# A change to a kernel

A Trainium2 kernel in Tile for eight cores. Each change is traced through the code before it is run; then its result is given, and at the end why.

## The inputs

From the reference program:

~~~python
kernel_name = 'mk_conv_preact_d2_conv_nchw256_d11418'
~~~

The reference program's inputs, by name, type and shape, before any split over the cores:

~~~text
x: bfloat16 [16, 256, 128, 128]
L0_conv_w1: bfloat16 [256, 256]
L0_conv_b1: bfloat16 [256]
L0_conv_w2: bfloat16 [256, 256]
L0_conv_b2: bfloat16 [256]
L1_conv_attn_w1: bfloat16 [64, 256]
L1_conv_attn_w2: bfloat16 [256, 64]
L1_conv_refine_w: bfloat16 [256, 1, 3, 3]
L1_conv_refine_b: bfloat16 [256]
~~~

## The kernel

This version passes the check below.

~~~python
import numpy as np
import concourse.bass as bass
from concourse import mybir
from concourse.libnrt import get_dma_mask_from_physical, ArmIdentity
F32 = mybir.dt.float32
BF16 = mybir.dt.bfloat16
ACT = mybir.ActivationFunctionType
OP = mybir.AluOpType
ENG = mybir.EngineType
NB = 16
NLAND = 4
NCR = 8
EPS = 1e-5
def input_shard_spec():
    return {}
def _arms(n=128):
    return {int(ArmIdentity(k, n=n).logical): ArmIdentity(k, n=n).pa for k in range(n)}
class Plan:
    HOP = 0.15
    def __init__(self, slots):
        self.tasks, self.slots = [], slots
    def add(self, name, eng, dur, fn, deps=(), prio=0, take=None, give=None):
        t = dict(name=name, eng=eng, dur=dur, fn=fn, prio=prio, take=take, give=give, n=len(self.tasks))
        t["deps"] = [d if isinstance(d, tuple) else (d, 0.0) for d in deps if d is not None]
        self.tasks.append(t)
        return t
    def order(self):
        free = {}
        slots = {k: [0.0] * n for k, n in self.slots.items()}
        users = {}
        for t in self.tasks:
            if t["give"] is not None:
                users[t["give"]["n"]] = users.get(t["give"]["n"], 0) + 1
        waiting = {t["n"]: len(t["deps"]) for t in self.tasks}
        after = {}
        for t in self.tasks:
            for d, _ in t["deps"]:
                after.setdefault(d["n"], []).append(t)
        ready = [t for t in self.tasks if not waiting[t["n"]]]
        out, last = [], {}
        while ready:
            best = None
            for t in ready:
                at = free.get(t["eng"], 0.0)
                for d, lat in t["deps"]:
                    hop = 0.0 if d["eng"] == t["eng"] else self.HOP
                    at = max(at, d["end"] + lat + hop)
                if t["take"]:
                    if not slots[t["take"]]:
                        continue
                    at = max(at, min(slots[t["take"]]) + self.HOP)
                key = (at, t["prio"], t["n"])
                if best is None or key < best[0]:
                    best = (key, t)
            assert best, [t["name"] for t in ready]
            (at, _, _), t = best
            ready.remove(t)
            t["start"], t["end"] = at, at + t["dur"]
            free[t["eng"]] = t["end"]
            if t["take"]:
                s = slots[t["take"]]
                s.remove(min(s))
            if t["give"] is not None:
                n = t["give"]["n"]
                users[n] -= 1
                last[n] = max(last.get(n, 0.0), t["end"])
                if not users[n]:
                    slots[t["give"]["take"]].append(last[n])
            out.append(t)
            for w in after.get(t["n"], ()):
                waiting[w["n"]] -= 1
                if not waiting[w["n"]]:
                    ready.append(w)
        assert len(out) == len(self.tasks), [t["name"] for t in self.tasks if "end" not in t][:8]
        out.sort(key=lambda t: (t["start"], t["n"]))
        return out
def kernel(tc, ins, outs):
    nc = tc.nc
    x, out = ins["x"], outs[0]
    xv = x.rearrange("b (h p) r w -> b p h r w", p=128)
    ov = out.rearrange(
        "b (h a i c) (k j r) w -> b h a j c k i (r w)", h=2, a=2, i=2, c=32, k=8, j=4, r=4
    )
    pid = nc.sync.partition_id()
    P = 128
    pidx = np.arange(P)
    table = np.concatenate(
        [
            (pidx[:, None] // 8 == pidx[None, :] // 8) / 8.0,
            (pidx[:, None] % 32 == pidx[None, :] % 32) / 64.0,
            (pidx[:, None] % 32 == pidx[None, :] % 32) * 1.0,
            (pidx[:, None] // 8 == pidx[None, :] // 8) / (8.0 * 16384),
            np.eye(P),
            (pidx[:, None] % 32 == np.arange(32)[None, :]) * 1.0,
            (pidx[:, None] // 32 == np.arange(4)[None, :]) * 1.0,
        ],
        axis=1,
    ).astype(np.float32)
    ktab = nc.inline_tensor(table, name="ktab")
    edge = np.ones((8, P, 4), np.float32)
    edge[0, :, 0] = 0
    edge[7, :, 1] = 0
    edge[:, :, 2:4] = 1 - edge[:, :, 0:2]
    etab = nc.inline_tensor(edge, name="etab")
    phys = _arms()
    with (
        tc.sbuf_pool(name="const", bufs=1) as cp,
        tc.sbuf_pool(name="xin", bufs=3) as xp,
        tc.sbuf_pool(name="work", bufs=1) as wp,
        tc.sbuf_pool(name="small", bufs=2) as sp,
        tc.psum_pool(name="mm", bufs=3) as mp,
        tc.psum_pool(name="ps", bufs=2) as pp,
    ):
        nc.scalar.preload_act_table_set("natural_log_exp_and_others")
        kt = cp.tile([P, table.shape[1]], F32, name="kt")
        et = cp.tile([P, 4], F32, name="et")
        w1n = cp.tile([P, 2, 256], BF16, name="w1n")
        w2n = cp.tile([P, 2, 256], BF16, name="w2n")
        a1n = cp.tile([64, 256], BF16, name="a1n")
        a2n = cp.tile([P, 2, 64], BF16, name="a2n")
        bb = cp.tile([P, 2, 2], BF16, name="bb")
        rw = cp.tile([P, 2, 9], BF16, name="rw")
        xt = {}
        def load(b):
            t = xp.tile([P, 2, 18, 128], BF16, name="xt")
            xt[b] = t
            nc.sync.dma_start(out=t[:, :, 1:17, :], in_=xv[b, :, :, bass.ds(pid * 16, 16), :])
            nc.sync.dma_start(out=t[:, :, 0:1, :], in_=xv[b, :, :, bass.ds((pid * 16 + 127) % 128, 1), :])
            nc.sync.dma_start(out=t[:, :, 17:18, :], in_=xv[b, :, :, bass.ds((pid * 16 + 16) % 128, 1), :])
        load(0)
        nc.scalar.dma_start(out=kt[:], in_=ktab[:, :])
        nc.scalar.dma_start(out=w1n[:], in_=ins["L0_conv_w1"].rearrange("(o p) i -> p o i", p=P))
        nc.scalar.dma_start(out=w2n[:], in_=ins["L0_conv_w2"].rearrange("(o p) i -> p o i", p=P))
        nc.scalar.dma_start(out=bb[:, 0, :], in_=ins["L0_conv_b1"].rearrange("(o p) -> p o", p=P))
        nc.scalar.dma_start(out=bb[:, 1, :], in_=ins["L0_conv_b2"].rearrange("(o p) -> p o", p=P))
        nc.scalar.dma_start(out=rw[:], in_=ins["L1_conv_refine_w"].rearrange("(h p) a u v -> p h (a u v)", p=P))
        nc.scalar.dma_start(out=a1n[:], in_=ins["L1_conv_attn_w1"][:, :])
        nc.scalar.dma_start(out=a2n[:], in_=ins["L1_conv_attn_w2"].rearrange("(o p) i -> p o i", p=P))
        nc.sync.dma_start(out=et[:], in_=etab[bass.ds(pid, 1)].rearrange("a p f -> (a p) f"))
        G, M64, M, GN = (kt[:, 128 * n : 128 * n + 128] for n in range(4))
        I128, D32, K4 = kt[:, 512:640], kt[:, 640:672], kt[:, 672:676]
        idb = cp.tile([P, P], BF16, name="idb")
        d32 = cp.tile([P, 32], BF16, name="d32")
        nc.vector.tensor_copy(idb[:], I128)
        nc.vector.tensor_copy(d32[:], D32)
        w1T = cp.tile([P, 2, 256], BF16, name="w1T")
        w2T = cp.tile([P, 2, 256], BF16, name="w2T")
        a1T = cp.tile([P, 2, 64], F32, name="a1T")
        a2T = cp.tile([64, 2, 128], F32, name="a2T")
        for wn, wT in ((w1n, w1T), (w2n, w2T)):
            for kh in range(2):
                ps = pp.tile([P, 512], F32, name="sm")
                for oh in range(2):
                    nc.tensor.matmul(
                        ps[:, oh * 128 : oh * 128 + 128],
                        lhsT=wn[:, oh, kh * 128 : kh * 128 + 128],
                        rhs=idb[:],
                        start=True,
                        stop=True,
                    )
                nc.vector.tensor_copy(wT[:, kh, :], ps[:, 0:256])
        ps = pp.tile([P, 512], F32, name="sm")
        for kh in range(2):
            nc.tensor.matmul(ps[:, kh * 64 : kh * 64 + 64], lhsT=a1n[:, kh * 128 : kh * 128 + 128], rhs=idb[0:64, 0:64], start=True, stop=True)
        nc.vector.tensor_copy(a1T[:].rearrange("p a b -> p (a b)"), ps[:, 0:128])
        ps = pp.tile([P, 512], F32, name="sm")
        for oh in range(2):
            nc.tensor.matmul(ps[0:64, oh * 128 : oh * 128 + 128], lhsT=a2n[:, oh, :], rhs=idb[:], start=True, stop=True)
        nc.vector.tensor_copy(a2T[:].rearrange("p a b -> p (a b)"), ps[0:64, 0:256])
        wd = cp.tile([P, 2, 9, 32], BF16, name="wd")
        rwf = cp.tile([P, 2, 9], F32, name="rwf")
        nc.vector.tensor_copy(rwf[:], rw[:])
        for h in range(2):
            for t in range(9):
                nc.vector.tensor_scalar(wd[:, h, t, :], d32[:], rwf[:, h, t : t + 1], None, op0=OP.mult)
        bf = cp.tile([P, 2, 2], F32, name="bf")
        nc.vector.tensor_copy(bf[:], bb[:])
        zeros = cp.tile([P, 36], F32, name="zeros")
        nc.vector.memset(zeros[:], 0.0)
        FS = [6, 8, 8, 64]
        exch = [[cp.tile([P, 8, FS[s]], F32, name=f"ex{s}_{q}") for q in range(2)] for s in range(4)]
        own = [[cp.tile([P, FS[s]], F32, name=f"own{s}_{q}") for q in range(2)] for s in range(4)]
        for q in range(2):
            nc.vector.memset(own[0][q][:], 1.0)
        land = [cp.tile([P, 8, 2, 512], BF16, name=f"land{q}") for q in range(NLAND)]
        crx = [cp.tile([1, 8, 1], F32, name=f"crx{q}") for q in range(NCR)]
        cro = [cp.tile([1, 1], F32, name=f"cro{q}") for q in range(NCR)]
        outs_shared = [e[:] for s in exch for e in s] + [t[:] for t in land] + [t[:] for t in crx]
        order = tc.manual_schedule(engines={ENG.PE, ENG.DVE, ENG.Activation, ENG.Pool, ENG.SP})
        with (
            tc.collective(replica_groups=[list(range(8))], shared_outs=outs_shared, sems=8 + NLAND + NCR) as cc,
            order,
        ):
            landsem = cc.sems[8 : 8 + NLAND]
            credsem = cc.sems[8 + NLAND :]
            V, G_, A_ = nc.vector, nc.gpsimd, nc.scalar
            plan = Plan({"mm": 3, "sm": 2})
            EXCH, XY = 7.0, mybir.AxisListType.XY
            S = {}
            T = {}
            def exchange(s, b):
                q = b % 2
                sem = cc.sems[2 * s + q]
                inc = cc.remote_dma_broadcast_einops(
                    exch[s][q][:], own[s][q][:], remote_sem=sem, repeat="R p f -> S p R f"
                )
                cc.wait_inc(sem, inc, acquire=[exch[s][q][:]])
            def small(b, name, w):
                S[name, b] = sp.tile([P] + list(w), F32, name=name)
                return S[name, b]
            def rsqrt(dst, src):
                A_.activation(dst, src, ACT.Ln)
                A_.activation(dst, dst, ACT.Exp, scale=-0.5)
            def psum(pool, key):
                if pool == "mm":
                    S[key] = mp.tile([P, 2, 512], F32, name="mm")
                else:
                    S[key] = pp.tile([P, 512], F32, name="sm")
                return S[key]
            def task(key, eng, dur, fn, deps=(), lag=0.0, **kw):
                b = key[1]
                def go():
                    with nc.named_scope(f"{key[0][0].upper()}{b}"):
                        fn()
                deps = [d if isinstance(d[-1], float) else (d, 0.0) for d in deps if d is not None]
                deps = [(T[d], lat) for d, lat in deps if d[1] >= 0]
                if "give" in kw:
                    kw["give"] = T[kw["give"]]
                T[key] = plan.add(key, eng, dur, go, deps, prio=b + lag, **kw)
            def stage_a(b):
                t = xt
                for h in range(2):
                    for n in range(4):
                        def f(h=h, n=n):
                            if (h, n) == (0, 0):
                                S["st", b] = sp.tile([P, 2, 4, 6], F32, name="st0")
                            V.bn_stats(S["st", b][:, h, n, :], xt[b][:, h, 1 + 4 * n : 5 + 4 * n, :].rearrange("p r w -> p (r w)"))
                        task(("a_bn", b, h, n), "DVE", 0.6, f, [(("ld", b), 6.0)])
                    def f(h=h):
                        V.bn_aggr(own[0][b % 2][:, 3 * h + 1 : 3 * h + 3], S["st", b][:, h].rearrange("p a b -> p (a b)"))
                    task(("a_ag", b, h), "DVE", 0.1, f, [(("a_bn", b, h, 3), 0.15), ("c_1", b - 2)])
                task(("a_x", b), "Pool", 0.1, lambda: exchange(0, b), [("a_ag", b, 0), ("a_ag", b, 1)])
            def fold_tasks(b, st, wT, scale, mean, bias, first, sc_task, prev_conv):
                def f_ml():
                    ml = S["ml" + st, b] = sp.tile([P, 2, 2], BF16, name="ml" + st)
                    G_.tensor_copy(ml[:, :, 0], mean())
                    G_.tensor_tensor(ml[:, :, 1], mean(), ml[:, :, 0], op=OP.subtract)
                task((st + "_ml", b), "Pool", 0.3, f_ml, [first])
                def f_ws():
                    ws = S["ws" + st, b] = sp.tile([P, 2, 256], BF16, name="ws" + st, bufs=1)
                    for kh in range(2):
                        V.tensor_scalar(ws[:, kh, :], wT[:, kh, :], scale()[:, kh : kh + 1], None, op0=OP.mult)
                task((st + "_ws", b), "DVE", 0.3, f_ws, [sc_task] + prev_conv, lag=-0.5)
                def f_bp():
                    ps = psum("sm", ("bp" + st, b))
                    ws, ml = S["ws" + st, b], S["ml" + st, b]
                    for oh in range(2):
                        for kh in range(2):
                            nc.tensor.matmul(
                                ps[:, 2 * oh : 2 * oh + 2],
                                lhsT=ws[:, kh, oh * 128 : oh * 128 + 128],
                                rhs=ml[:, kh, :],
                                start=(kh == 0),
                                stop=(kh == 1),
                            )
                task((st + "_bp", b), "PE", 0.25, f_bp, [(st + "_ws", b), (st + "_ml", b)], lag=-0.5, take="sm")
                def f_bs():
                    bs = small(b, "bs" + st, [2])
                    pv = S["bp" + st, b][:, 0:4].rearrange("p (o l) -> p o l", l=2)
                    V.tensor_tensor(bs[:], bias, pv[:, :, 0], op=OP.subtract)
                    V.tensor_tensor(bs[:], bs[:], pv[:, :, 1], op=OP.subtract)
                task((st + "_bs", b), "DVE", 0.2, f_bs, [(st + "_bp", b)], lag=-0.5, give=(st + "_bp", b))
            def conv_unit(b, st, src, oh, u):
                def f():
                    ps = psum("mm", ("mm" + st, b, oh, u))
                    ws = S["ws" + st, b]
                    for kh in range(2):
                        for q in range(2):
                            r0 = 1 + 8 * u + 4 * q
                            nc.tensor.matmul(
                                ps[:, q, :],
                                lhsT=ws[:, kh, oh * 128 : oh * 128 + 128],
                                rhs=src()[:, kh, r0 : r0 + 4, :],
                                start=(kh == 0),
                                stop=(kh == 1),
                            )
                return f
            def conv_halo(b, st, src, oh):
                def f():
                    ps = psum("sm", ("sm" + st, b, oh))
                    ws = S["ws" + st, b]
                    for kh in range(2):
                        nc.tensor.matmul(
                            ps[:, 0:256],
                            lhsT=ws[:, kh, oh * 128 : oh * 128 + 128],
                            rhs=src()[:, kh, 0:18:17, :],
                            start=(kh == 0),
                            stop=(kh == 1),
                        )
                return f
            def stage_b(b):
                def f1():
                    mv = S["mv", b] = sp.tile([P, 2, 2], F32, name="mv0", bufs=4)
                    for h in range(2):
                        V.bn_aggr(mv[:, h, :], exch[0][b % 2][:, :, 3 * h : 3 * h + 3])
                    mean, var = mv[:, :, 0], mv[:, :, 1]
                    e4 = small(b, "e40", [4])
                    V.tensor_copy(e4[:, 0:2], mean)
                    V.tensor_tensor(e4[:, 2:4], mean, mean, op=OP.mult)
                    V.tensor_tensor(e4[:, 2:4], e4[:, 2:4], var, op=OP.add)
                task(("b_1", b), "DVE", 0.7, f1, [(("a_x", b), EXCH)], lag=-0.5)
                def f2():
                    ps = psum("sm", ("bg", b))
                    nc.tensor.matmul(ps[:, 0:4], lhsT=G, rhs=S["e40", b][:], start=True, stop=True)
                task(("b_2", b), "PE", 0.1, f2, [("b_1", b)], lag=-0.5, take="sm")
                def f3():
                    g4 = small(b, "g40", [4])
                    V.tensor_copy(g4[:], S["bg", b][:, 0:4])
                    sq = small(b, "sq0", [2])
                    V.tensor_tensor(sq[:], g4[:, 0:2], g4[:, 0:2], op=OP.mult)
                    V.tensor_tensor(sq[:], g4[:, 2:4], sq[:], op=OP.subtract)
                    sc = small(b, "sc0", [2])
                    V.tensor_scalar(sc[:], sq[:], EPS, EPS * EPS, op0=OP.mult, op1=OP.add)
                    V.tensor_tensor(sc[:], sc[:], S["mv", b][:, :, 1], op=OP.add)
                task(("b_3", b), "DVE", 0.7, f3, [("b_2", b)], lag=-0.5, give=("b_2", b))
                task(("b_4", b), "ACT", 0.4, lambda: rsqrt(S["sc0", b][:], S["sc0", b][:]), [("b_3", b)], lag=-0.5)
                fold_tasks(
                    b, "b", w1T, lambda: S["sc0", b], lambda: S["mv", b][:, :, 0], bf[:, 0, :], ("b_1", b), ("b_4", b),
                    [("b_pe", b - 1, 1, 1), ("b_hp", b - 1, 1)],
                )
                for oh in range(2):
                    for u in range(2):
                        free = [("c_pe", b - 2, 1, 1), ("c_hp", b - 2, 1)]
                        task(("b_pe", b, oh, u), "PE", 1.06, conv_unit(b, "b", lambda: xt[b], oh, u), [("b_bp", b)] + free, take="mm")
                        def f(oh=oh, u=u):
                            if (oh, u) == (0, 0):
                                S["ht", b] = wp.tile([P, 2, 18, 128], BF16, name="ht", bufs=2)
                            n = 2 * oh + u
                            A_.activation(
                                S["ht", b][:, oh, 1 + 8 * u : 9 + 8 * u, :].rearrange("p r w -> p (r w)"),
                                S["mmb", b, oh, u][:].rearrange("p a b -> p (a b)"),
                                ACT.Relu,
                                bias=S["bsb", b][:, oh : oh + 1],
                                accum_out=own[1][b % 2][:, n : n + 1],
                            )
                        task(("b_ev", b, oh, u), "ACT", 1.12, f, [("b_pe", b, oh, u), ("b_bs", b)] + free, give=("b_pe", b, oh, u))
                        def f(oh=oh, u=u):
                            n = 2 * oh + u
                            d = S["ht", b][:, oh, 1 + 8 * u : 9 + 8 * u, :].rearrange("p r w -> p (r w)")
                            jk = wp.tile([P, 1024], BF16, name="junk")
                            V.scalar_tensor_tensor(
                                jk[:], d, 1.0, d, op0=OP.mult, op1=OP.mult, accum_out=own[1][b % 2][:, 4 + n : 5 + n]
                            )
                        task(("b_sq", b, oh, u), "DVE", 1.15, f, [("b_ev", b, oh, u), ("d_1", b - 2)])
                    task(("b_hp", b, oh), "PE", 0.28, conv_halo(b, "b", lambda: xt[b], oh), [("b_bp", b), ("c_hp", b - 2, 1), ("b_pe", b, oh, 1)], lag=0.1, take="sm")
                    def f(oh=oh):
                        pv = S["smb", b, oh][:, 0:256].rearrange("p (r w) -> p r w", r=2)
                        A_.activation(S["ht", b][:, oh, 0:18:17, :], pv, ACT.Relu, bias=S["bsb", b][:, oh : oh + 1])
                    task(("b_he", b, oh), "ACT", 0.37, f, [("b_hp", b, oh), ("b_bs", b), ("b_ev", b, 0, 0)], lag=0.1, give=("b_hp", b, oh))
                task(("b_x", b), "Pool", 0.1, lambda: exchange(1, b), [("b_sq", b, oh, u) for oh in range(2) for u in range(2)])
            def gather_sums(s, b, name):
                rd = small(b, name, [2, 2])
                v = exch[s][b % 2][:].rearrange("p k (s o u) -> p (s o) k u", s=2, u=2)
                V.tensor_reduce(rd[:].rearrange("p a b -> p (a b)"), v, axis=XY, op=OP.add)
                return rd
            def stage_c(b):
                def f1():
                    rd = gather_sums(1, b, "rd1")
                    mv = small(b, "mv1", [2, 2])
                    V.tensor_scalar(mv[:], rd[:], 1.0 / 16384, None, op0=OP.mult)
                    sc = small(b, "sc1", [2])
                    V.tensor_tensor(sc[:], mv[:, 0, :], mv[:, 0, :], op=OP.mult)
                    V.tensor_tensor(sc[:], mv[:, 1, :], sc[:], op=OP.subtract)
                    V.tensor_scalar(sc[:], sc[:], 0.0, EPS, op0=OP.max, op1=OP.add)
                task(("c_1", b), "DVE", 0.7, f1, [(("b_x", b), EXCH)], lag=-0.5)
                task(("c_2", b), "ACT", 0.4, lambda: rsqrt(S["sc1", b][:], S["sc1", b][:]), [("c_1", b)], lag=-0.5)
                fold_tasks(
                    b, "c", w2T, lambda: S["sc1", b], lambda: S["mv1", b][:, 0, :], bf[:, 1, :], ("c_1", b), ("c_2", b),
                    [("c_pe", b - 1, 1, 1), ("c_hp", b - 1, 1)],
                )
                for oh in range(2):
                    for u in range(2):
                        free = [("f_pe", b - 3, 1, 1)]
                        need = [("c_bp", b), ("b_ev", b, 1, 1)] + free
                        task(("c_pe", b, oh, u), "PE", 1.06, conv_unit(b, "c", lambda: S["ht", b], oh, u), need, take="mm")
                        def f(oh=oh, u=u):
                            if (oh, u) == (0, 0):
                                S["x1", b] = wp.tile([P, 2, 18, 132], BF16, name="x1", bufs=3)
                            n = 2 * oh + u
                            A_.activation(
                                S["x1", b][:, oh, 1 + 8 * u : 9 + 8 * u, 2:130],
                                S["mmc", b, oh, u][:].rearrange("p a (r w) -> p (a r) w", w=128),
                                ACT.Relu,
                                bias=S["bsc", b][:, oh : oh + 1],
                                accum_out=own[2][b % 2][:, n : n + 1],
                            )
                        task(("c_ev", b, oh, u), "ACT", 1.12, f, [("c_pe", b, oh, u), ("c_bs", b)] + free, give=("c_pe", b, oh, u))
                        on_pool = oh == 0
                        def f(oh=oh, u=u, eng=G_ if on_pool else V):
                            r = slice(1 + 8 * u, 9 + 8 * u)
                            d = S["x1", b][:, oh, r, 2:130]
                            eng.tensor_tensor(d, d, xt[b][:, oh, r, :], op=OP.add)
                        task(("c_ad", b, oh, u), "Pool" if on_pool else "DVE", 2.0 if on_pool else 0.6, f, [("c_ev", b, oh, u)])
                        on_act = oh == 0
                        def f(oh=oh, u=u, on_act=on_act):
                            n = 2 * oh + u
                            d = S["x1", b][:, oh, 1 + 8 * u : 9 + 8 * u, 2:130]
                            o = own[2][b % 2][:, 4 + n : 5 + n]
                            jk = wp.tile([P, 1024], BF16, name="junka" if on_act else "junk")
                            jv = jk[:].rearrange("p (r w) -> p r w", w=128)
                            if on_act:
                                A_.activation(jv, d, ACT.Square, accum_out=o)
                            else:
                                V.scalar_tensor_tensor(jv, d, 1.0, d, op0=OP.mult, op1=OP.mult, accum_out=o)
                        task(("c_sq", b, oh, u), "ACT" if on_act else "DVE", 1.15, f, [("c_ad", b, oh, u), ("f_1", b - 2) if oh else None])
                    task(("c_hp", b, oh), "PE", 0.28, conv_halo(b, "c", lambda: S["ht", b], oh), [("c_bp", b), ("b_he", b, 1), ("c_pe", b, oh, 1)], lag=0.1, take="sm")
                    def f(oh=oh):
                        pv = S["smc", b, oh][:, 0:256].rearrange("p (r w) -> p r w", r=2)
                        A_.activation(S["x1", b][:, oh, 0:18:17, 2:130], pv, ACT.Relu, bias=S["bsc", b][:, oh : oh + 1])
                    task(("c_he", b, oh), "ACT", 0.37, f, [("c_hp", b, oh), ("c_bs", b), ("c_ev", b, 0, 0)], lag=0.1, give=("c_hp", b, oh))
                    def f(oh=oh):
                        d = S["x1", b][:, oh, 0:18:17, 2:130]
                        V.tensor_tensor(d, d, xt[b][:, oh, 0:18:17, :], op=OP.add)
                    task(("c_ha", b, oh), "DVE", 0.2, f, [("c_he", b, oh)], lag=0.1)
                task(("c_x", b), "Pool", 0.1, lambda: exchange(2, b), [("c_sq", b, oh, u) for oh in range(2) for u in range(2)])
            def stage_d(b):
                def f1():
                    rd = gather_sums(2, b, "rd2")
                    V.scalar_tensor_tensor(rd[:, 0, :], S["mv", b][:, :, 0], 16384.0, rd[:, 0, :], op0=OP.mult, op1=OP.add)
                task(("d_1", b), "DVE", 0.3, f1, [(("c_x", b), EXCH)], lag=-0.5)
                def f2():
                    ps = psum("sm", ("dg", b))
                    nc.tensor.matmul(ps[:, 0:4], lhsT=GN, rhs=S["rd2", b][:].rearrange("p a b -> p (a b)"), start=True, stop=True)
                task(("d_2", b), "PE", 0.1, f2, [("d_1", b)], lag=-0.5, take="sm")
                task(("d_3", b), "DVE", 0.1, lambda: V.tensor_copy(small(b, "g42", [4])[:], S["dg", b][:, 0:4]), [("d_2", b)], lag=-0.5, give=("d_2", b))
                def f4():
                    g4, t = S["g42", b], S["x1", b]
                    mo = small(b, "mo", [2, 2])
                    G_.tensor_copy(
                        t[:, :, :, 1:131:129],
                        g4[:, 0:2].rearrange("p (h a b) -> p h a b", a=1, b=1).broadcast_to([P, 2, 18, 2]),
                    )
                    for h in range(2):
                        G_.tensor_scalar(mo[:, h, :], et[:, 2:4], g4[:, h : h + 1], None, op0=OP.mult)
                def f5(h, e):
                    row = S["x1", b][:, h, 17 * e, 2:130]
                    G_.tensor_scalar(row, row, et[:, e : e + 1], S["mo", b][:, h, e : e + 1], op0=OP.mult, op1=OP.add)
                task(("d_4", b), "Pool", 0.85, f4, [("d_3", b)], lag=-0.5)
                task(("d_5", b, 0), "Pool", 0.85, lambda: (f5(0, 0), f5(0, 1)), [("d_4", b), ("c_ha", b, 0)], lag=-0.5)
                task(("d_5", b, 1), "Pool", 0.85, lambda: (f5(1, 0), f5(1, 1)), [("d_4", b), ("c_ha", b, 1)], lag=-0.5)
                def f6():
                    g4 = S["g42", b]
                    rs = small(b, "rs", [2])
                    V.tensor_tensor(rs[:], g4[:, 0:2], g4[:, 0:2], op=OP.mult)
                    V.tensor_tensor(rs[:], g4[:, 2:4], rs[:], op=OP.subtract)
                    V.tensor_scalar(rs[:], rs[:], 0.0, EPS, op0=OP.max, op1=OP.add)
                task(("d_6", b), "DVE", 0.4, f6, [("d_3", b)])
                task(("d_7", b), "ACT", 0.4, lambda: rsqrt(S["rs", b][:], S["rs", b][:]), [("d_6", b)])
                def f8():
                    pm = small(b, "pm", [2])
                    V.scalar_tensor_tensor(pm[:], S["rd2", b][:, 0, :], 1.0 / 16384, S["g42", b][:, 0:2], op0=OP.mult, op1=OP.subtract)
                    V.tensor_tensor(pm[:], pm[:], S["rs", b][:], op=OP.mult)
                task(("d_8", b), "DVE", 0.3, f8, [("d_7", b)])
                def f9():
                    ps = psum("sm", ("da", b))
                    for kh in range(2):
                        nc.tensor.matmul(ps[0:64, 0:1], lhsT=a1T[:, kh, :], rhs=S["pm", b][:, kh : kh + 1], start=(kh == 0), stop=(kh == 1))
                task(("d_9", b), "PE", 0.15, f9, [("d_8", b)], take="sm")
                def f10():
                    hid = S["hid", b] = sp.tile([64, 1], F32, name="hid")
                    V.tensor_copy(hid[:], S["da", b][0:64, 0:1])
                    V.scalar_tensor_tensor(hid[:], hid[:], 0.01, hid[:], op0=OP.mult, op1=OP.max)
                task(("d_10", b), "DVE", 0.3, f10, [("d_9", b)], give=("d_9", b))
                def f11():
                    ps = psum("sm", ("db", b))
                    for oh in range(2):
                        nc.tensor.matmul(ps[:, oh : oh + 1], lhsT=a2T[:, oh, :], rhs=S["hid", b][:], start=True, stop=True)
                task(("d_11", b), "PE", 0.15, f11, [("d_10", b)], take="sm")
                task(
                    ("d_12", b), "DVE", 0.1,
                    lambda: V.tensor_scalar(small(b, "ga", [2])[:], S["db", b][:, 0:2], -1.0, 85.0, op0=OP.mult, op1=OP.min),
                    [("d_11", b)], give=("d_11", b),
                )
                task(("d_13", b), "ACT", 0.2, lambda: A_.activation(S["ga", b][:], S["ga", b][:], ACT.Exp), [("d_12", b)])
                def f14():
                    ga = S["ga", b]
                    V.tensor_scalar(ga[:], ga[:], 1.0, None, op0=OP.add)
                    V.reciprocal(ga[:], ga[:])
                    V.tensor_tensor(ga[:], ga[:], S["rs", b][:], op=OP.mult)
                    g8 = small(b, "g8", [2, 4])
                    for h in range(2):
                        V.tensor_scalar(g8[:, h, :], K4, ga[:, h : h + 1], None, op0=OP.mult)
                task(("d_14", b), "DVE", 0.8, f14, [("d_13", b)])
                def f15():
                    ps = psum("sm", ("dm", b))
                    nc.tensor.matmul(ps[:, 0:8], lhsT=M, rhs=S["g8", b][:].rearrange("p a b -> p (a b)"), start=True, stop=True)
                task(("d_15", b), "PE", 0.1, f15, [("d_14", b)], take="sm")
                def f16():
                    gp = small(b, "gp", [2, 8])
                    V.tensor_copy(gp[:, 0, :], S["dm", b][:, 0:8])
                    V.tensor_tensor(gp[:, 1, :], gp[:, 0, :], gp[:, 0, :], op=OP.mult)
                task(("d_16", b), "DVE", 0.25, f16, [("d_15", b)], give=("d_15", b))
            TAPS = [1, 4, 7, 0, 3, 6, 2, 5, 8]
            def stage_e(b):
                ob = own[3][b % 2][:].rearrange("p (u f) -> p u f", f=8)
                for h in range(2):
                    for pr in range(2):
                        def f(h=h, pr=pr):
                            ps = psum("mm", ("mme", b, h, pr))
                            t = S["x1", b]
                            for n, tap in enumerate(TAPS):
                                dr, dc = tap // 3, tap % 3
                                for ii in range(2):
                                    i = 2 * pr + ii
                                    for j in range(4):
                                        nc.tensor.matmul(
                                            ps[32 * j : 32 * j + 32, ii, :].rearrange("p (r w) -> p r w", w=128),
                                            lhsT=wd[32 * i : 32 * i + 32, h, tap, :],
                                            rhs=t[32 * i : 32 * i + 32, h, 4 * j + dr : 4 * j + dr + 4, 1 + dc : 129 + dc],
                                            start=(n == 0),
                                            stop=(n == 8),
                                            skip_group_check=True,
                                        )
                        task(("e_pe", b, h, pr), "PE", 2.4, f, [("d_5", b, h), ("f_pe", b - 2, 1, 1)], take="mm")
                        free = []
                        u = 4 * h + 2 * pr
                        def f(h=h, pr=pr, u=u):
                            if u == 0:
                                S["ct", b] = wp.tile([P, 8, 512], BF16, name="ct", bufs=2)
                            A_.activation(S["ct", b][:, u : u + 2, :], S["mme", b, h, pr][:], ACT.Identity)
                        task(("e_ev", b, h, pr), "ACT", 1.0, f, [("e_pe", b, h, pr)] + free, give=("e_pe", b, h, pr))
                        def f(u=u):
                            for ii in range(2):
                                V.bn_stats(ob[:, u + ii, 0:6], S["ct", b][:, u + ii, :])
                        task(("e_bn", b, h, pr), "DVE", 1.25, f, [("e_ev", b, h, pr)])
                    def f(h=h):
                        raw = ob[:, 4 * h : 4 * h + 4, 0:6].rearrange("p u (e f) -> p u e f", f=3)
                        sq = small(b, f"sqc{h}", [4, 2])
                        V.tensor_tensor(sq[:], raw[:, :, :, 1], raw[:, :, :, 1], op=OP.mult)
                        V.scalar_tensor_tensor(
                            ob[:, 4 * h : 4 * h + 4, 6:8], raw[:, :, :, 2], 1.0 / 256, sq[:], op0=OP.mult, op1=OP.add
                        )
                    task(("e_q", b, h), "DVE", 0.3, f, [("e_bn", b, h, 0), ("e_bn", b, h, 1)])
                task(("e_x", b), "Pool", 0.1, lambda: exchange(3, b), [("e_q", b, 0), ("e_q", b, 1)])
            def stage_f(b):
                def f1():
                    ex = exch[3][b % 2][:].rearrange("p k (u f) -> p u k f", f=8)
                    ms = small(b, "ms", [2, 8])
                    raw = ex[:, :, :, 0:6].rearrange("p u k (e f) -> p u k e f", f=3)
                    V.tensor_reduce(ms[:, 0, :], raw[:, :, :, :, 1], axis=XY, op=OP.add)
                    V.tensor_reduce(ms[:, 1, :], ex[:, :, :, 6:8], axis=XY, op=OP.add)
                task(("f_1", b), "DVE", 0.45, f1, [(("e_x", b), EXCH)], lag=-0.5)
                def f2():
                    ps = psum("sm", ("fm", b))
                    nc.tensor.matmul(ps[:, 0:16], lhsT=M64, rhs=S["ms", b][:].rearrange("p a b -> p (a b)"), start=True, stop=True)
                task(("f_2", b), "PE", 0.1, f2, [("f_1", b)], lag=-0.5, take="sm")
                def f3():
                    me = small(b, "me", [2, 8])
                    V.tensor_copy(me[:].rearrange("p a b -> p (a b)"), S["fm", b][:, 0:16])
                    va = small(b, "va", [8])
                    gp = S["gp", b]
                    V.tensor_tensor(va[:], me[:, 0, :], me[:, 0, :], op=OP.mult)
                    V.tensor_tensor(va[:], me[:, 1, :], va[:], op=OP.subtract)
                    V.scalar_tensor_tensor(va[:], va[:], 0.0, gp[:, 1, :], op0=OP.max, op1=OP.mult)
                    V.tensor_scalar(va[:], va[:], EPS, None, op0=OP.add)
                task(("f_3", b), "DVE", 0.8, f3, [("f_2", b), ("d_16", b)], lag=-0.5, give=("f_2", b))
                task(("f_4", b), "ACT", 0.4, lambda: rsqrt(S["va", b][:], S["va", b][:]), [("f_3", b)], lag=-0.5)
                def f5():
                    sc = small(b, "scf", [8])
                    me = S["me", b]
                    V.tensor_tensor(sc[:], S["va", b][:], S["gp", b][:, 0, :], op=OP.mult)
                    s9 = small(b, "s9", [2, 8])
                    V.tensor_scalar(s9[:, 0, :], sc[:], 0.99, None, op0=OP.mult)
                    V.tensor_tensor(s9[:, 1, :], s9[:, 0, :], me[:, 0, :], op=OP.mult)
                    bi = small(b, "bif", [8])
                    V.scalar_tensor_tensor(bi[:], sc[:], -1.0, me[:, 0, :], op0=OP.mult, op1=OP.mult)
                task(("f_5", b), "DVE", 0.6, f5, [("f_4", b)], lag=-0.5)
                def f6(h):
                    if h == 0:
                        s1 = small(b, "s1", [8])
                        G_.tensor_scalar(s1[:], S["scf", b][:], 0.01, None, op0=OP.mult)
                        S["dgn", b] = sp.tile([P, 8, 128], BF16, name="dgn", bufs=1)
                    for u in range(4 * h, 4 * h + 4):
                        G_.tensor_scalar(S["dgn", b][:, u, :], idb[:], S["s1", b][:, u : u + 1], None, op0=OP.mult)
                for h in range(2):
                    task(("f_6", b, h), "Pool", 2.4, lambda h=h: f6(h), [("f_5", b), ("f_6", b, 0) if h else None, ("f_pe", b - 1, 1, 1)], lag=-0.4)
                for h in range(2):
                    for pr in range(2):
                        f_unit(b, h, pr)
            def f_unit(b, h, pr):
                U = 4 * b + 2 * h + pr
                s, k = U % NLAND, U % NCR
                u0 = 4 * h + 2 * pr
                prev = lambda k: ((U - k) // 4, (U - k) // 2 % 2, (U - k) % 2)
                def f():
                    o = S["mx", U] = wp.tile([P, 2, 512], BF16, name="mx", bufs=3)
                    s9 = S["s9", b]
                    for ii in range(2):
                        u = u0 + ii
                        V.tensor_scalar(
                            o[:, ii, :], S["ct", b][:, u, :], s9[:, 0, u : u + 1], s9[:, 1, u : u + 1], op0=OP.mult, op1=OP.max
                        )
                task(("f_mx", b, h, pr), "DVE", 0.65, f, [("f_5", b), ("f_pe", *prev(3))], lag=-0.3)
                def f():
                    ps = psum("mm", ("mmf", b, h, pr))
                    t, c, o = S["x1", b], S["ct", b], S["mx", U]
                    for ii in range(2):
                        i = 2 * pr + ii
                        for j in range(4):
                            nc.tensor.matmul(
                                ps[32 * j : 32 * j + 32, ii, :].rearrange("p (r w) -> p r w", w=128),
                                lhsT=d32[32 * i : 32 * i + 32, :],
                                rhs=t[32 * i : 32 * i + 32, h, 4 * j + 1 : 4 * j + 5, 2:130],
                                start=True,
                                stop=False,
                                skip_group_check=True,
                            )
                    for ii in range(2):
                        nc.tensor.matmul(ps[:, ii, :], lhsT=idb[:], rhs=o[:, ii, :], start=False, stop=False, skip_group_check=True)
                    for ii in range(2):
                        u = u0 + ii
                        nc.tensor.matmul(
                            ps[:, ii, :], lhsT=S["dgn", b][:, u, :], rhs=c[:, u, :], start=False, stop=True, skip_group_check=True
                        )
                task(("f_pe", b, h, pr), "PE", 1.5, f, [("f_mx", b, h, pr), ("f_6", b, h), ("store", *prev(NLAND))], take="mm")
                def f():
                    for ii in range(2):
                        A_.activation(
                            land[s][:, 0, ii, :], S["mmf", b, h, pr][:, ii, :], ACT.Identity, bias=S["bif", b][:, u0 + ii : u0 + ii + 1]
                        )
                if U >= NLAND:
                    def f_cr():
                        G_.memset(land[s][:, 0, 0, 0:1], 1.0)
                        G_.tensor_copy(cro[k][:], land[s][0:1, 0, 0, 0:1])
                        S["inc", k] = cc.remote_dma_broadcast_einops(
                            crx[k][:], cro[k][:], remote_sem=credsem[k], repeat="R p f -> S p R f"
                        )
                    task(("f_cr", b, h, pr), "Pool", 0.25, f_cr, [("store", *prev(NLAND))], lag=-0.5)
                task(
                    ("f_ev", b, h, pr), "ACT", 1.2, f, [("f_pe", b, h, pr), ("f_cr", b, h, pr) if U >= NLAND else None],
                    give=("f_pe", b, h, pr),
                )
                def f():
                    if U >= NLAND:
                        cc.wait_inc(credsem[k], S["inc", k], acquire=[crx[k][:]], block_collective=True)
                    deliver(b, h, pr, s)
                task(
                    ("f_dl", b, h, pr), "Pool", 0.2, f,
                    [(("f_cr", b, h, pr), EXCH) if U >= NLAND else None, ("f_ev", b, h, pr)], lag=-0.5,
                )
                task(("store", b, h, pr), "ST", 5.85, lambda: None, [(("f_dl", b, h, pr), 6.0)])
            def deliver(b, h, pr, s):
                for arm in tc.SwitchCoreId(engines=[ENG.Pool, ENG.SP], n=128):
                    rank = arm.logical % 8
                    base = arm.logical - rank
                    root = phys[base]
                    if rank:
                        cc.remote_dma(
                            land[s][:, rank, :, :],
                            land[s][:, 0, :, :],
                            remote_sem=landsem[s],
                            pid=root.pnc,
                            routing_id=root.rid,
                            dma_engine_mask=get_dma_mask_from_physical(arm.pa.phys, root.phys),
                        )
                    else:
                        n = sum(
                            get_dma_mask_from_physical(phys[base + r].phys, root.phys).bit_count() for r in range(1, 8)
                        )
                        cc.wait_inc(landsem[s], n, acquire=[land[s][:]])
                        for j in range(4):
                            nc.sync.dma_start(out=ov[b, h, pr, j], in_=land[s][32 * j : 32 * j + 32])
            for b in range(NB):
                if b:
                    task(("ld", b), "SP", 2.0, lambda b=b: load(b), [("c_ad", b - 3, 0, 1), ("c_ad", b - 3, 1, 1), ("c_ha", b - 3, 1)])
                else:
                    task(("ld", b), "SP", 0.1, lambda: None)
                stage_a(b)
                stage_b(b)
                stage_c(b)
                stage_d(b)
                stage_e(b)
                stage_f(b)
            for t in plan.order():
                t["fn"]()
~~~

## The check

Each version is built for the chip and then run in the instruction-level simulator with its race detector on. The run must end, and the outputs must be finite and agree with the reference within bounds. A version can fail by a data race, a semaphore race, a deadlock, NaN or inf, wrong values, a read of memory that it has not written, or a refusal by the build. The simulator fills memory that was never written with NaN and refuses most reads of bytes that still belong to an earlier tile. Tile gives a tile its slot at its first write; tiles of one tag take their slots in the order in which the code first writes them, while other ready work may be reordered; a deadlock over slots is found when the kernel is built.

## Change 1, to the kernel above

~~~diff
--- before.py
+++ after.py
@@ -188,11 +188,12 @@
         outs_shared = [e[:] for s in exch for e in s] + [t[:] for t in land] + [t[:] for t in crx]
         order = tc.manual_schedule(engines={ENG.PE, ENG.DVE, ENG.Activation, ENG.Pool, ENG.SP})
         with (
-            tc.collective(replica_groups=[list(range(8))], shared_outs=outs_shared, sems=8 + NLAND + NCR) as cc,
+            tc.collective(replica_groups=[list(range(8))], shared_outs=outs_shared, sems=8 + 2 * NLAND + NCR) as cc,
             order,
         ):
             landsem = cc.sems[8 : 8 + NLAND]
-            credsem = cc.sems[8 + NLAND :]
+            credsem = cc.sems[8 + NLAND : 8 + NLAND + NCR]
+            sentsem = cc.sems[8 + NLAND + NCR :]
             V, G_, A_ = nc.vector, nc.gpsimd, nc.scalar
             plan = Plan({"mm": 3, "sm": 2})
             EXCH, XY = 7.0, mybir.AxisListType.XY
@@ -344,14 +345,17 @@
                                 accum_out=own[1][b % 2][:, n : n + 1],
                             )
                         task(("b_ev", b, oh, u), "ACT", 1.12, f, [("b_pe", b, oh, u), ("b_bs", b)] + free, give=("b_pe", b, oh, u))
-                        def f(oh=oh, u=u):
+                        on_act = (oh, u) == (0, 1)
+                        def f(oh=oh, u=u, on_act=on_act):
                             n = 2 * oh + u
                             d = S["ht", b][:, oh, 1 + 8 * u : 9 + 8 * u, :].rearrange("p r w -> p (r w)")
-                            jk = wp.tile([P, 1024], BF16, name="junk")
-                            V.scalar_tensor_tensor(
-                                jk[:], d, 1.0, d, op0=OP.mult, op1=OP.mult, accum_out=own[1][b % 2][:, 4 + n : 5 + n]
-                            )
-                        task(("b_sq", b, oh, u), "DVE", 1.15, f, [("b_ev", b, oh, u), ("d_1", b - 2)])
+                            jk = wp.tile([P, 1024], BF16, name="junka" if on_act else "junk")
+                            o = own[1][b % 2][:, 4 + n : 5 + n]
+                            if on_act:
+                                A_.activation(jk[:], d, ACT.Square, accum_out=o)
+                            else:
+                                V.scalar_tensor_tensor(jk[:], d, 1.0, d, op0=OP.mult, op1=OP.mult, accum_out=o)
+                        task(("b_sq", b, oh, u), "ACT" if on_act else "DVE", 1.15, f, [("b_ev", b, oh, u), ("d_1", b - 2)])
                     task(("b_hp", b, oh), "PE", 0.28, conv_halo(b, "b", lambda: xt[b], oh), [("b_bp", b), ("c_hp", b - 2, 1), ("b_pe", b, oh, 1)], lag=0.1, take="sm")
                     def f(oh=oh):
                         pv = S["smb", b, oh][:, 0:256].rearrange("p (r w) -> p r w", r=2)
@@ -395,13 +399,13 @@
                                 accum_out=own[2][b % 2][:, n : n + 1],
                             )
                         task(("c_ev", b, oh, u), "ACT", 1.12, f, [("c_pe", b, oh, u), ("c_bs", b)] + free, give=("c_pe", b, oh, u))
-                        on_pool = oh == 0
+                        on_pool = False
                         def f(oh=oh, u=u, eng=G_ if on_pool else V):
                             r = slice(1 + 8 * u, 9 + 8 * u)
                             d = S["x1", b][:, oh, r, 2:130]
                             eng.tensor_tensor(d, d, xt[b][:, oh, r, :], op=OP.add)
                         task(("c_ad", b, oh, u), "Pool" if on_pool else "DVE", 2.0 if on_pool else 0.6, f, [("c_ev", b, oh, u)])
-                        on_act = oh == 0
+                        on_act = True
                         def f(oh=oh, u=u, on_act=on_act):
                             n = 2 * oh + u
                             d = S["x1", b][:, oh, 1 + 8 * u : 9 + 8 * u, 2:130]
@@ -412,7 +416,7 @@
                                 A_.activation(jv, d, ACT.Square, accum_out=o)
                             else:
                                 V.scalar_tensor_tensor(jv, d, 1.0, d, op0=OP.mult, op1=OP.mult, accum_out=o)
-                        task(("c_sq", b, oh, u), "ACT" if on_act else "DVE", 1.15, f, [("c_ad", b, oh, u), ("f_1", b - 2) if oh else None])
+                        task(("c_sq", b, oh, u), "ACT" if on_act else "DVE", 1.15, f, [("c_ad", b, oh, u), ("f_1", b - 2)])
                     task(("c_hp", b, oh), "PE", 0.28, conv_halo(b, "c", lambda: S["ht", b], oh), [("c_bp", b), ("b_he", b, 1), ("c_pe", b, oh, 1)], lag=0.1, take="sm")
                     def f(oh=oh):
                         pv = S["smc", b, oh][:, 0:256].rearrange("p (r w) -> p r w", r=2)
@@ -649,20 +653,32 @@
                     [(("f_cr", b, h, pr), EXCH) if U >= NLAND else None, ("f_ev", b, h, pr)], lag=-0.5,
                 )
                 task(("store", b, h, pr), "ST", 5.85, lambda: None, [(("f_dl", b, h, pr), 6.0)])
+            def sent(s, mask):
+                cc.wait_inc(
+                    sentsem[s], mask.bit_count(), acquire_for_writing=[land[s][:, 0]], block_collective=True
+                )
             def deliver(b, h, pr, s):
+                U = 4 * b + 2 * h + pr
                 for arm in tc.SwitchCoreId(engines=[ENG.Pool, ENG.SP], n=128):
                     rank = arm.logical % 8
                     base = arm.logical - rank
                     root = phys[base]
                     if rank:
+                        mask = get_dma_mask_from_physical(arm.pa.phys, root.phys)
+                        if U >= 3:
+                            sent((U - 3) % NLAND, mask)
                         cc.remote_dma(
                             land[s][:, rank, :, :],
                             land[s][:, 0, :, :],
                             remote_sem=landsem[s],
                             pid=root.pnc,
                             routing_id=root.rid,
-                            dma_engine_mask=get_dma_mask_from_physical(arm.pa.phys, root.phys),
+                            dma_engine_mask=mask,
+                            local_sem=sentsem[s],
                         )
+                        if U == 4 * NB - 1:
+                            for v in range(U - 2, U + 1):
+                                sent(v % NLAND, mask)
                     else:
                         n = sum(
                             get_dma_mask_from_physical(phys[base + r].phys, root.phys).bit_count() for r in range(1, 8)
~~~

### Trace

1. Hunks in order.
 - Hunk 1: `sems` grows by NLAND. `credsem` becomes an 8-entry slice and `sentsem` takes the last 4.
 - Hunk 2: `b_sq` for (oh,u)=(0,1) moves to ACT, writing `junka` and own[1] column 5.
 - Hunk 3: all four `c_ad` go to DVE (x1, xt), and all four `c_sq` go to ACT (`junka`, own[2] columns 4..7).
 - Hunk 4: every `c_sq` now depends on `f_1` of b-2.
 - Hunk 5: `sent` is new. `remote_dma` gains `local_sem=sentsem[s]`, ranks 1..7 wait for the send of U-3 at deliver U, and there is a tail drain at U=63.

2. Semaphore slices. The total is 8+8+8=24. landsem is 8..11, credsem is 12..19 and sentsem is 20..23. The exchanges use 2s+q, so 0..7. Nothing overlaps, and 24 is far below the 256 per core.

3. `b_sq` on ACT. `A_.activation(jk[:], d, ACT.Square, accum_out=o)` reads BF16 ht rows written by `b_ev` on the same engine. o is own[1][q][:,5:6], with n=1. Columns 0..3 come from `b_ev`, and 4, 6 and 7 from DVE, so all eight are written before `b_x`, which depends on all four `b_sq`. `junka` is [P,1024] BF16, the shape `c_sq` already uses, so no space is added. Square already ran on ACT in `c_sq`. Operands are SBUF with an F32 accumulator.

4. `on_act` rebinding. Could the later `f` capture the wrong flag? Both functions bind `on_act=on_act` as a default, and the engine string is evaluated at once. That closes it.

5. `c_ad` on DVE. `eng=G_ if on_pool else V` binds V. Both inputs and the output start at partition 0, so the hang condition over different start quadrants does not arise. x1 columns 2:130 were written by `c_ev`, and xt by the load. The `ld` dependencies still name `c_ad` of b-3.

6. `c_sq` on ACT for oh=1. own[2] columns 6 and 7 are now ACT writes, and `c_x` still depends on all four. Does the added `("f_1", b-2)` close a cycle? `f_1` of b-2 needs `e_x` of b-2, which needs only older images, and oh=1 carried that edge already. No cycle.

7. Counts on `sentsem`. The increment is the number of DMA engines in `mask`, and the wait uses `mask.bit_count()` with the same mask.
 - U=0,1,2 send on slots 0,1,2 with no wait.
 - U=3 waits slot 0 (send 0), then sends slot 3.
 - U=4 waits slot 1 (send 1), then sends slot 0.
 - U=30 waits slot 3 (send 27), then sends slot 2.
 - U=63 waits slot 0 (send 60), sends slot 3, then drains 61, 62 and 63 on slots 1, 2 and 3.
 Each slot has one send in flight when it is counted, and all 64 are consumed. No semaphore is shared by two outstanding sends.

8. Deadlock. A rank's wait on its own send depends on a DMA that was already issued and on no later credit. The root waits landsem as before. At the tail the waits follow the last send. No circular wait is visible.

9. Is source slot land[s][:,0] protected until its send has read it? The next writer is `f_cr` of U+4, `G_.memset(land[s][:, 0, 0, 0:1], 1.0)`, then `f_ev`. The wait for send U is placed in deliver U+3. So safety needs `f_cr(U+4)` to come after `f_dl(U+3)` on Pool. The dependency of `f_cr(V)` is only `("store", *prev(NLAND))`, that is store V-4. Nothing names `f_dl(V-1)`.

10. Trip V=4. `f_cr(4)` needs store(0), which ends at least 6.0+5.85=11.85 after `f_dl(0)`. `f_dl(3)` belongs to the same image and its first-round deliveries need no credit, so it probably precedes. This slot is likely safe.

11. Trip V=5. `f_cr(5)` needs store(1). `f_dl(1)` follows `f_dl(0)` by a unit or so, under 5.85, so store(1) runs straight after store(0) and ends 5.85 later. `f_dl(4)` has `(("f_cr", b, h, pr), EXCH)`, so it starts at least 0.25+7.0 after store(0) ends. It also needs `f_ev(4)` of image 1, one whole image period later. `plan.order()` sorts by start, so `f_cr(5)` precedes `f_dl(4)`.

12. What that means on rank 1. Pool emits the memset of slot 1 for V=5 before `sent(1, mask)`, the wait for send 1. The same happens for V=6 and V=7, and in middle images for 4b+1..4b+3. The `store` task is `lambda: None`, so it orders nothing at run time.

13. Could another chain order the memset after the send? The root's `wait_inc(landsem[s], ...)` feeds its SP stores, and the credit that follows them comes from the root's own `f_cr(5)`. The ranks wait for that credit only in `f_dl(5)`, after their memset. An exchange may carry an indirect order through the root's SP loads, but nothing printed places one reliably in between. The Trainium skill's DMA page says that only the full completion count shows a transfer is finished, and that count is taken after the memset.

14. Whether the builder still tracks the source read by its own semaphore once `local_sem` is given is not printed. The explicit `acquire_for_writing=[land[s][:, 0]]` indicates that this wait is what returns the bytes.

15. Weighing. The compute moves are clean, and the sentsem counts match. The fault found is the early Pool memset of land[1] over a send whose completion has not been awaited, met first near V=5. Expected form: a data race between the local read of `remote_dma` and `f_cr`'s memset. A pass stays possible if the builder orders that read itself.

Verdict before the run: it fails with a data race (chance of passing: 40 in 100).

### Result

The version failed with a data race.

~~~text
concourse.bass_interp.WorkerRaceCondition: Worker process crashed during simulation: 2 (exit code 1), 3 (exit code 1), 4 (exit code 1), 5 (exit code 1), 6 (exit code 1), 7 (exit code 1)
Worker 2 raised bass_rust.RaceCondition: Single-core race (core 1)
WRITE(land1_212) without proper synchronization with prior op READ(land1_212) that updates collective_21_88 to 16, but this WRITE only waited on collective_21_88 >= 0. The prior op reads the source of core 1's remote-DMA group 14: 1 of 1 directions arrived; core 0 semaphore 110: arrival value 40, this WRITE is ordered after 0 (semaphore values counted in increments since the start of the program). The prior op is SDMA packets on hostgen queue block 1 (after this core's REBASE #1) engines 0,1,2,3,4,5,6,7,8,9,10,11,12,13,14,15 (#14 on engine 0).
Prior Instruction I-2041 :  PL RemoteDMAHostgenTriggerAnt wait:S[monotonic_255]>=R[Pool_monotonic_255_cnt] out=[dt.bfloat16@land1_212_set+1024:[[8192, 128], [1, 1024]]] in=[dt.bfloat16@land1_212_set:[[8192, 128], [1, 1024]]] local_sem_update=SyncUpdate(sync_type='semaphore', id=122, ant_name='collective_21_88', update_mode='sem-add-imm', update_value=16, update_reg=None) dma_engine_masks=[65535] alu_ops=[0] n_srcs=[1] n_dsts=[1] dst_core_ids=[4] dst_routing_ids=[0] dst_write_sems=[110] dst_write_sem_names=['collective_9_88'] src_core_ids=[256] src_read_sems=[256] src_read_sem_names=['']  layer [cut]
Current Instruction I-2967 :  PL Memset wait:S[DMAHW0_88]>=80 out=[dt.bfloat16@land1_212_set:[[8192, 128], [1, 1]]] mode=Const constant=16256  update:S[Pool_88]++1 layer=timed_kernel/F1
Prior Instruction Traceback:
File "kernel.py", line 701, in kernel
t["fn"]()
File "kernel.py", line 225, in go
fn()
File "kernel.py", line 650, in f
deliver(b, h, pr, s)
File "kernel.py", line 670, in deliver
cc.remote_dma(
~~~

## Trying a fix

Steps 9 to 12 found it: scope F1 and land1 identify U=5; collective_21 is sentsem[1], 16 owed, 0 awaited. The wait belongs in f_cr; a later deliver is too late. Likewise, all-ACT c_sq leaves f_1 of b-2 plan-only; oh=1 c_ad restores its DVE order before c_x.

~~~diff
--- before.py
+++ after.py
@@ -405,5 +405,5 @@
                             d = S["x1", b][:, oh, r, 2:130]
                             eng.tensor_tensor(d, d, xt[b][:, oh, r, :], op=OP.add)
-                        task(("c_ad", b, oh, u), "Pool" if on_pool else "DVE", 2.0 if on_pool else 0.6, f, [("c_ev", b, oh, u)])
+                        task(("c_ad", b, oh, u), "Pool" if on_pool else "DVE", 2.0 if on_pool else 0.6, f, [("c_ev", b, oh, u), ("f_1", b - 2) if oh else None])
                         on_act = True
                         def f(oh=oh, u=u, on_act=on_act):
@@ -635,4 +635,8 @@
                 if U >= NLAND:
                     def f_cr():
+                        for arm in tc.SwitchCoreId(engines=[ENG.Pool, ENG.SP], n=128):
+                            rank = arm.logical % 8
+                            if rank:
+                                sent(s, get_dma_mask_from_physical(arm.pa.phys, phys[arm.logical - rank].phys))
                         G_.memset(land[s][:, 0, 0, 0:1], 1.0)
                         G_.tensor_copy(cro[k][:], land[s][0:1, 0, 0, 0:1])
@@ -666,6 +670,4 @@
                     if rank:
                         mask = get_dma_mask_from_physical(arm.pa.phys, root.phys)
-                        if U >= 3:
-                            sent((U - 3) % NLAND, mask)
                         cc.remote_dma(
                             land[s][:, rank, :, :],
@@ -678,5 +680,5 @@
                         )
                         if U == 4 * NB - 1:
-                            for v in range(U - 2, U + 1):
+                            for v in range(U - 3, U + 1):
                                 sent(v % NLAND, mask)
                     else:
~~~

f_cr of U=4..63 now waits for sends 0..59 before its memset, and the tail waits for 60..63, so all 64 are counted once, with one send open per slot. f_ev follows f_cr and inherits the wait. The new risks are the empty root arm of the extra switch, whose count the join must pad, and another order between cores lost when work left Pool and DVE. No wait names a later event, so a deadlock is unlikely. Chance of passing: 72 in 100.

The patched version passed the check.

The run confirms that declaring send U-4 in `f_cr`, before the memset, removes the race; the patched version was not run on a chip. The patch cures the fault. It gives up the wait's place in deliver U and adds a core switch to each `f_cr` from U=4 on, with a Pool wait on ranks 1 to 7. The `c_ad` edge was not tested alone, so its need is not proven: no run showed a race there.

## Why change 1 failed

The deciding rule is that a `wait_inc` orders only what comes after it. With `acquire_for_writing=` this core's later writes of the named buffer wait for the count, and with `block_collective=True` it also runs as a Pool wait. A memset issued before the declaration gets nothing from it, and an edge on the empty `store` task does not put the declaration first.

On a chip the memset could put 1.0 into bytes still being sent: the Trainium skill's DMA page says that only the full count shows a transfer finished. The kernel before the change has the same memset without `local_sem`; likely the builder tracked the read there, in code not printed.

The trace in hindsight. The forecast was right, by the true cause. Steps 9 to 12 decided it, and they hold.

Recounted: 24 semaphores, `sentsem` at 20 to 23, 11.85 after `f_dl(0)`, 5.85 against 7.25. The counts hold, and the times hold with the plan's `HOP` of 0.15 left out. With it, `store(0)` ends at least 12.0 after `f_dl(0)` ends; counted from the end of `store(0)`, `f_cr(5)` can start at 6.0 and `f_dl(4)` no earlier than 7.4.

The result settles the doubts in steps 13 and 14: no exchange ordered the memset, and the builder did not order the read without the declared wait. Step 11's "a unit or so" and "one whole image period later" and step 10's "probably" were guesses. Step 12's V=6, V=7 and middle images did not fail on their own in any run; the patched version places the wait before the memset for them too. An early `f_ev` on row 0 would have been a further race; no run showed it, and in the patched version `f_ev` follows `f_cr` and its declaration.

Step 6 asked of the moved `c_sq` only whether its `f_1` edge closes a cycle. It did not ask whether that edge, now from DVE to ACT, still orders anything at run time. The patched version puts the edge on `c_ad` for oh=1 as well. Step 3 left the same question open for the moved `b_sq` and its `d_1` edge; there the three `b_sq` that stay on DVE still carry that edge ahead of `b_x`.

To carry over. When a send's source is released by a declared wait on a local semaphore, check that every rewrite of that source, small token writes included, is issued after the declaration in the planned order, or is ordered after the full count in some other way; a dependency on an empty task such as `store` does not ensure it.
